# Reordered accumulation and evacuation of the edge sums, batched column-register loads, finer waits, and the sorted-window path enabled by its test

A Trainium2 kernel in raw Bass, reviewed for correctness before it was run.

## The reference

~~~python
import numpy as np
import jax
import jax.numpy as jnp
def _softmax(x, axis=-1):
    return jax.nn.softmax(x, axis=axis)
def _gelu(x):
    return jax.nn.gelu(x, approximate=True)
def _silu(x):
    return jax.nn.silu(x)
def _sigmoid(x):
    return jax.nn.sigmoid(x)
def _layernorm(x, axis=-1, eps=1e-05):
    m = jnp.mean(x, axis=axis, keepdims=True)
    v = jnp.var(x, axis=axis, keepdims=True)
    return (x - m) / jnp.sqrt(v + eps)
def _scatter_add(tgt, idx, src, axis=0):
    return tgt.at[idx].add(src)
def _segment_sum(src, seg, n):
    return jax.ops.segment_sum(src, seg, n)
kernel_name = 'mk_gnn_resnorm_d2_gnn_r32_443ba5'
def setup_inputs(seed: int=0):
    np.random.seed(seed)
    _w = jnp.asarray
    def _rec_inputs():
        import jax
        import jax.numpy as jnp
        _gk = jax.random.key(seed)
        x = -0.0006008 + 1.001 * jax.random.normal(jax.random.fold_in(_gk, 1), (3125, 128), jnp.float32)
        src = jax.random.randint(jax.random.fold_in(_gk, 2), (50000,), 0, 3125, jnp.int32)
        dst = jnp.minimum((3125 * jax.random.uniform(jax.random.fold_in(_gk, 3), (50000,)) ** 2.0).astype(jnp.int32), 99999)
        _o = jnp.argsort(dst, stable=True)
        src = src[_o]
        dst = dst[_o]
        edge_type_4 = jax.random.randint(jax.random.fold_in(_gk, 13), (50000,), 0, 4, jnp.int32)
        edge_weight = jax.random.uniform(jax.random.fold_in(_gk, 14), (50000,), jnp.float32, 0.0, 0.999996)
        return (x, src, dst, edge_type_4, edge_weight)
    x, src, dst, edge_type_4, edge_weight = _rec_inputs()
    def _L0_gnn_setup():
        import jax, jax.numpy as jnp
        import numpy as np
        NUM_RELATIONS = 4
        N_NODES = 625
        N_EDGES = 10000
        F_IN = 128
        HID = 128
        EMB = 128
        def _rgcn_conv(x, src, dst, edge_type, edge_weight, W, root, bias):
            xj = x[src]
            m = jnp.zeros((xj.shape[0], W.shape[2]), dtype=x.dtype)
            for r in range(W.shape[0]):
                mask = (edge_type == r).astype(x.dtype)[:, None]
                m = m + mask * (xj @ W[r])
            m = m * edge_weight[:, None]
            out = jax.ops.segment_sum(m, dst, num_segments=x.shape[0])
            return out + x @ root + bias
        key = jax.random.key(seed)
        ks = jax.random.split(key, 10)
        return {'x': jax.random.normal(ks[0], (N_NODES, F_IN), dtype=jnp.float32), 'edge_index': jax.random.randint(ks[1], (2, N_EDGES), 0, N_NODES, dtype=jnp.int64 if jax.config.jax_enable_x64 else jnp.int32).astype(jnp.int32), 'edge_type': jax.random.randint(ks[2], (N_EDGES,), 0, NUM_RELATIONS).astype(jnp.int32), 'edge_weight': jax.random.uniform(ks[3], (N_EDGES,), dtype=jnp.float32), 'W1': jax.random.normal(ks[4], (NUM_RELATIONS, F_IN, HID), dtype=jnp.float32) * 0.05, 'root1': jax.random.normal(ks[5], (F_IN, HID), dtype=jnp.float32) * 0.05, 'b1': jax.random.normal(ks[6], (HID,), dtype=jnp.float32) * 0.05, 'W2': jax.random.normal(ks[7], (NUM_RELATIONS, HID, EMB), dtype=jnp.float32) * 0.05, 'root2': jax.random.normal(ks[8], (HID, EMB), dtype=jnp.float32) * 0.05, 'b2': jax.random.normal(ks[9], (EMB,), dtype=jnp.float32) * 0.05}
    _L0_gnn_all = _L0_gnn_setup()
    _L0_gnn_in = {k: v for k, v in _L0_gnn_all.items() if k in ('W1', 'root1', 'b1', 'W2', 'root2', 'b2')}
    del _L0_gnn_all
    def _L1_gnn_setup():
        import jax, jax.numpy as jnp
        import numpy as np
        N_NODES = 50000
        N_EDGES = 20000
        H_DIM = 128
        key = jax.random.key(seed)
        k1, k2, k3, k4 = jax.random.split(key, 4)
        node_feat = jax.random.normal(k1, (N_NODES, H_DIM), dtype=jnp.float32)
        src = jax.random.randint(k2, (N_EDGES,), 0, N_NODES, dtype=jnp.int64)
        dst = jax.random.randint(k3, (N_EDGES,), 0, N_NODES, dtype=jnp.int64)
        limit = np.sqrt(6.0 / (2 * H_DIM + H_DIM)).astype(np.float32)
        W = jax.random.uniform(k4, (2 * H_DIM, H_DIM), minval=-limit, maxval=limit, dtype=jnp.float32)
        b = jnp.zeros((H_DIM,), dtype=jnp.float32)
        return {'node_feat': node_feat, 'src': src, 'dst': dst, 'W': W, 'b': b}
    _L1_gnn_all = _L1_gnn_setup()
    _L1_gnn_in = {k: v for k, v in _L1_gnn_all.items() if k in ('W', 'b')}
    del _L1_gnn_all
    return {'x': x, 'src': src, 'dst': dst, 'edge_type_4': edge_type_4, 'edge_weight': edge_weight, 'L0_gnn_W1': _L0_gnn_in['W1'], 'L0_gnn_root1': _L0_gnn_in['root1'], 'L0_gnn_b1': _L0_gnn_in['b1'], 'L0_gnn_W2': _L0_gnn_in['W2'], 'L0_gnn_root2': _L0_gnn_in['root2'], 'L0_gnn_b2': _L0_gnn_in['b2'], 'L1_gnn_W': _L1_gnn_in['W'], 'L1_gnn_b': _L1_gnn_in['b']}
def reference(x, src, dst, edge_type_4, edge_weight, L0_gnn_W1, L0_gnn_root1, L0_gnn_b1, L0_gnn_W2, L0_gnn_root2, L0_gnn_b2, L1_gnn_W, L1_gnn_b):
    import jax
    import jax.numpy as jnp
    def _L0_gnn_ref(x, edge_index, edge_type, edge_weight, W1, root1, b1, W2, root2, b2):
        import jax, jax.numpy as jnp
        import numpy as np
        NUM_RELATIONS = 4
        N_NODES = 625
        N_EDGES = 10000
        F_IN = 128
        HID = 128
        EMB = 128
        def _rgcn_conv(x, src, dst, edge_type, edge_weight, W, root, bias):
            xj = x[src]
            m = jnp.zeros((xj.shape[0], W.shape[2]), dtype=x.dtype)
            for r in range(W.shape[0]):
                mask = (edge_type == r).astype(x.dtype)[:, None]
                m = m + mask * (xj @ W[r])
            m = m * edge_weight[:, None]
            out = jax.ops.segment_sum(m, dst, num_segments=x.shape[0])
            return out + x @ root + bias
        src, dst = (edge_index[0], edge_index[1])
        ew = (edge_weight - edge_weight.min()) / (edge_weight.max() - edge_weight.min() + 1e-08)
        h = jax.nn.relu(_rgcn_conv(x, src, dst, edge_type, ew, W1, root1, b1))
        h = _rgcn_conv(h, src, dst, edge_type, ew, W2, root2, b2)
        return h
    def _L1_gnn_ref(node_feat, src, dst, W, b):
        import jax, jax.numpy as jnp
        import numpy as np
        N_NODES = 50000
        N_EDGES = 20000
        H_DIM = 128
        msg = jnp.concatenate([node_feat[src], node_feat[dst]], axis=-1)
        edge_feat = msg @ W + b
        agg = jax.ops.segment_sum(edge_feat, dst, num_segments=node_feat.shape[0])
        return jax.nn.sigmoid(agg) + jax.nn.softplus(node_feat)
    edge_index = jnp.stack([src, dst])
    x = _layernorm(x + _L0_gnn_ref(x, edge_index, edge_type_4, edge_weight, L0_gnn_W1, L0_gnn_root1, L0_gnn_b1, L0_gnn_W2, L0_gnn_root2, L0_gnn_b2), axis=-1)
    x = _layernorm(x + _L1_gnn_ref(x, src, dst, L1_gnn_W, L1_gnn_b), axis=-1)
    return x
_drawn_inputs = setup_inputs
def setup_inputs(seed=0):
    import zlib
    import numpy as np
    out = dict(_drawn_inputs(seed))
    spreads = {'L1_gnn_b': (0.0, 0.1)}
    factors = {}
    for name, (base, spread) in spreads.items():
        noise = np.random.default_rng([zlib.crc32(name.encode()), seed]).standard_normal(out[name].shape)
        drawn = base * np.exp(spread * noise) if base else spread * noise
        out[name] = jnp.asarray(drawn.astype(out[name].dtype))
    for name, factor in factors.items():
        out[name] = (out[name] * factor).astype(out[name].dtype)
    return out
~~~

## The kernel before

This version passed the check below.

~~~python
import numpy as np
import concourse.bass as bass
from concourse import mybir
from contextlib import ExitStack
N_NODES, FEAT, N_EDGES, RELS = 3125, 128, 50000, 4
P = 128
BLOCKS = -(-N_NODES // P)
NP = BLOCKS * P
TILES = -(-N_EDGES // P)
LAST_EDGES = N_EDGES - (TILES - 1) * P
U = 17
ITERS = TILES // U
HALVES = [(0, 9), (9, U)]
assert ITERS * U == TILES
BANK = 512
WIN = 64
STRIDE = BANK - WIN
BANKS = -(-N_NODES // STRIDE)
DEG = BANKS * BANK
ALLN = BANKS * STRIDE
GROUPS = -(-BLOCKS // 4)
STAGES = 4
EPS = 1e-5
def group_blocks(g):
    return min(4, BLOCKS - 4 * g)
def build(nc, x, srcs, dsts, types, weights, w1, root1, b1, w2, root2, b2, w3, b3, out):
    fp32, bf16, i32 = mybir.dt.float32, mybir.dt.bfloat16, mybir.dt.int32
    ALU, ACT, AX = mybir.AluOpType, mybir.ActivationFunctionType, mybir.AxisListType
    tables = [nc.dram_tensor(f"table{n}", (NP, RELS * FEAT if n < 2 else FEAT), fp32, kind="Internal").ap()
              for n in range(3)]
    rows = [t.rearrange("n (r f) -> (n r) f", f=FEAT) for t in tables[:2]] + [tables[2]]
    with ExitStack() as ctx:
        def sb(name, shape, dt=fp32):
            return ctx.enter_context(nc.sbuf_tensor(name, shape, dt))
        def sem(name):
            return ctx.enter_context(nc.semaphore(name))
        x_nm = sb("x_nm", [P, BLOCKS, FEAT])
        src_i = sb("src_i", [P, TILES], i32)
        dst_i = sb("dst_i", [P, TILES], i32)
        typ_i = sb("typ_i", [P, TILES], i32)
        ew = sb("ew", [P, TILES])
        wall = [sb(f"wall{n}", [P, RELS, FEAT]) for n in range(2)]
        root = [sb(f"root{n}", [P, FEAT]) for n in range(2)]
        bias = [sb(f"bias{n}", [P, 1]) for n in range(2)]
        wtop = sb("wtop", [P, FEAT])
        wbot = sb("wbot", [P, FEAT])
        b3row = sb("b3row", [8, FEAT])
        iota = sb("iota", [P, ALLN])
        part = sb("part", [P, 1])
        ident = sb("ident", [P, P])
        ones_row = sb("ones_row", [1, P])
        zeros = sb("zeros", [P, BANK], bf16)
        row_sel = sb("row_sel", [8, BANKS, P])
        bank_col = sb("bank_col", [P, BANKS, 8], bf16)
        eps = sb("eps", [P, 1])
        dst_f = sb("dst_f", [P, TILES])
        base_f = sb("base_f", [P, TILES])
        rel_f = sb("rel_f", [P, TILES])
        bank_f = sb("bank_f", [P, TILES])
        idx12 = sb("idx12", [P, TILES], i32)
        w12 = sb("w12", [P, TILES])
        w3m = sb("w3m", [P, TILES])
        col_i = sb("col_i", [1, TILES], i32)
        deg_col_i = sb("deg_col_i", [1, TILES], i32)
        col_t = sb("col_t", [1, TILES])
        ext = sb("ext", [P, 4])
        ext_all = sb("ext_all", [P, 4])
        scale2 = sb("scale2", [P, 2])
        ok_f = sb("ok_f", [1, 2])
        ok_i = sb("ok_i", [1, 1], i32)
        idx_slot = sb("idx_slot", [P, U], i32)
        msg = sb("msg", [P, U, FEAT])
        sel = sb("sel", [P, U, WIN])
        deg_sel = sb("deg_sel", [P, U, WIN], bf16)
        deg_bank = sb("deg_bank", [P, U, 8], bf16)
        wide_sel = sb("wide_sel", [P, 2, ALLN])
        wide_deg = sb("wide_deg", [P, 2, ALLN], bf16)
        stage = sb("stage", [P, STAGES, BANK])
        x_t = sb("x_t", [P, NP])
        h_t = sb("h_t", [P, NP])
        z_t = sb("z_t", [P, NP])
        x2_nm = sb("x2_nm", [P, BLOCKS, FEAT])
        x2_t = sb("x2_t", [P, NP])
        u_nm = x_nm
        deg_sb = sb("deg_sb", [8, BANK])
        b3_sel = sb("b3_sel", [8, BANKS, FEAT])
        deg_x = sb("deg_x", [P, BANKS, BANK])
        shared = sb("shared", [P, BANKS - 1, WIN])
        shared2 = sb("shared2", [P, BANKS - 1, WIN])
        stats = sb("stats", [P, BLOCKS, 6])
        mv = sb("mv", [P, BLOCKS, 2])
        rstd = sb("rstd", [P, BLOCKS])
        nmr = sb("nmr", [P, BLOCKS])
        ps = ctx.enter_context(nc.psum_tensor("ps", [P, 8 * BANK], fp32))
        acc = ps[:, 0:BANKS * BANK].rearrange("p (j c) -> p j c", c=BANK)
        def tail_of(t):
            return t[:, 0:ALLN].rearrange("p (j c) -> p j c", c=STRIDE)[:, 1:BANKS, 0:WIN]
        s_ld_x, s_ld_e, s_ld_w = sem("s_ld_x"), sem("s_ld_e"), sem("s_ld_w")
        s_clear, s_const, s_order = sem("s_clear"), sem("s_const"), sem("s_order")
        s_dstf, s_base_mm, s_ext, s_ext_all, s_edges = (
            sem("s_dstf"), sem("s_base_mm"), sem("s_ext"), sem("s_ext_all"), sem("s_edges"))
        s_xt_mm, s_xt = sem("s_xt_mm"), sem("s_xt")
        s_tab_mm, s_tab_sb = sem("s_tab_mm"), sem("s_tab_sb")
        s_tab_out = [sem(f"s_tab_out{n}") for n in range(STAGES)]
        s_idx, s_gate = sem("s_idx"), sem("s_gate")
        s_msg = [sem(f"s_msg{k}") for k in range(U)]
        s_sel, s_deg_sel, s_used = sem("s_sel"), sem("s_deg_sel"), sem("s_used")
        s_sum = sem("s_sum")
        s_deg, s_b3, s_deg_mm, s_deg_b = sem("s_deg"), sem("s_b3"), sem("s_deg_mm"), sem("s_deg_b")
        s_h_act, s_h_dve = sem("s_h_act"), sem("s_h_dve")
        s_z, s_zn, s_stat, s_std, s_rstd, s_x2 = (
            sem("s_z"), sem("s_zn"), sem("s_stat"), sem("s_std"), sem("s_rstd"), sem("s_x2"))
        s_x2t_mm, s_x2t, s_dx, s_sp, s_u = sem("s_x2t_mm"), sem("s_x2t"), sem("s_dx"), sem("s_sp"), sem("s_u")
        s_ov, s_sig, s_sn, s_stat2, s_std2, s_rstd2, s_y, s_out = (
            sem("s_ov"), sem("s_sig"), sem("s_sn"), sem("s_stat2"), sem("s_std2"), sem("s_rstd2"),
            sem("s_y"), sem("s_out"))
        block = ctx.enter_context(nc.Block())
        FIRST_PIECE = [0, BLOCKS, 2 * BLOCKS, 2 * BLOCKS + GROUPS]
        BATCHES = [(0, 16), (16, BLOCKS)]
        def batch_of(b):
            return next(n for n, (lo, hi) in enumerate(BATCHES) if lo <= b < hi)
        def table_done(layer, slot):
            return 16 * len([n for n in range(FIRST_PIECE[layer + 1]) if n % STAGES == slot])
        @block.sync
        def _(sp):
            sp.dma_start(dst_i[:, :], dsts).then_inc(s_ld_e, 16)
            sp.dma_start(x_nm[:, :, :], x.rearrange("(b p) f -> p b f", p=P)).then_inc(s_ld_x, 16)
            sp.dma_start(wall[0][:, :, :], w1.rearrange("r i o -> i r o")).then_inc(s_ld_w, 16)
            sp.dma_start(root[0][:, :], root1).then_inc(s_ld_w, 16)
            sp.dma_start(bias[0][:, :], b1.rearrange("(f a) -> f a", a=1)).then_inc(s_ld_w, 16)
            sp.dma_start(wall[1][:, :, :], w2.rearrange("r i o -> i r o")).then_inc(s_ld_w, 16)
            sp.dma_start(root[1][:, :], root2).then_inc(s_ld_w, 16)
            sp.dma_start(bias[1][:, :], b2.rearrange("(f a) -> f a", a=1)).then_inc(s_ld_w, 16)
            sp.dma_start(wtop[:, :], w3[0:FEAT, :]).then_inc(s_ld_w, 16)
            sp.dma_start(wbot[:, :], w3[FEAT:2 * FEAT, :]).then_inc(s_ld_w, 16)
            sp.dma_start(b3row[:, :], b3.rearrange("(a f) -> a f", a=1).to_broadcast([8, FEAT])).then_inc(s_ld_w, 16)
            for layer in range(3):
                for n in range(FIRST_PIECE[layer], FIRST_PIECE[layer + 1]):
                    sp.wait_ge(s_tab_sb, n + 1)
                    b = n - FIRST_PIECE[layer]
                    if layer < 2:
                        dest, piece = tables[layer][b * P:(b + 1) * P, :], stage[:, n % STAGES, :]
                    else:
                        k = group_blocks(b)
                        dest = tables[2][4 * b * P:(4 * b + k) * P, :].rearrange("(q p) f -> p q f", p=P)
                        piece = stage[:, n % STAGES, 0:k * FEAT].rearrange("p (q f) -> p q f", f=FEAT)
                    sp.dma_start(dest, piece).then_inc(s_tab_out[n % STAGES], 16)
            count = 0
            for g in range(GROUPS):
                sp.wait_ge(s_y, min(4 * g + 4, BLOCKS))
                full = [b for b in range(4 * g, 4 * g + group_blocks(g)) if (b + 1) * P <= N_NODES]
                if full:
                    lo, hi = full[0], full[-1] + 1
                    sp.dma_start(out[lo * P:hi * P, :].rearrange("(b p) f -> p b f", p=P),
                                 x2_nm[:, lo:hi, :]).then_inc(s_out, 16)
                    count += 1
                if len(full) < group_blocks(g):
                    sp.dma_start(out[(BLOCKS - 1) * P:N_NODES, :],
                                 x2_nm[0:N_NODES - (BLOCKS - 1) * P, BLOCKS - 1, :]).then_inc(s_out, 16)
                    count += 1
            sp.wait_ge(s_out, 16 * count)
        @block.gpsimd
        def _(pool):
            nc.gpsimd.memset(ident[:, :], 0.0).then_inc(s_clear, 1)
            nc.gpsimd.memset(row_sel[:, :, :], 0.0).then_inc(s_clear, 1)
            nc.gpsimd.iota(iota[:, :], [[1, ALLN]], base=0, channel_multiplier=0,
                           allow_small_or_imprecise_dtypes=True).then_inc(s_const, 1)
            nc.gpsimd.iota(part[:, :], [[0, 1]], base=0, channel_multiplier=1,
                           allow_small_or_imprecise_dtypes=True).then_inc(s_const, 1)
            pool.wait_ge(s_clear, 2)
            nc.gpsimd.affine_select(out=ident[:, :], in_=ident[:, :], compare_op=ALU.not_equal, fill=1.0,
                                    base=0, pattern=[[-1, P]], channel_multiplier=1).then_inc(s_const, 1)
            nc.gpsimd.affine_select(out=row_sel[:, :, :], in_=row_sel[:, :, :], compare_op=ALU.not_equal,
                                    fill=1.0, base=0, pattern=[[-1, BANKS], [0, P]],
                                    channel_multiplier=1).then_inc(s_const, 1)
            pool.wait_ge(s_ext, 4)
            nc.gpsimd.partition_all_reduce(ext_all[:, :], ext[:, :], P, bass.bass_isa.ReduceOp.max)\
                .then_inc(s_ext_all, 1)
            for layer in range(3):
                for n in range(STAGES):
                    pool.wait_ge(s_tab_out[n], table_done(layer, n))
                with pool.Fori(0, ITERS) as i:
                    for half, (lo, hi) in enumerate(HALVES):
                        pool.wait_ge(s_idx, 2 * i + (2 * ITERS * layer + half + 1))
                        pool.sem_inc(s_gate, 1)
                        for k in range(lo, hi):
                            pool.indirect_dma_start(
                                msg[:, k, :], None, rows[layer],
                                bass.IndirectOffsetOnAxis(idx_slot[:, k:k + 1], 0)).then_inc(s_msg[k], 16)
        @block.scalar
        def _(act):
            act.dma_start(src_i[:, :], srcs).then_inc(s_ld_e, 16)
            act.dma_start(typ_i[:, :], types).then_inc(s_ld_e, 16)
            act.dma_start(ew[:, :], weights).then_inc(s_ld_e, 16)
            def table_pieces(layer):
                for n in range(FIRST_PIECE[layer], FIRST_PIECE[layer + 1]):
                    act.wait_ge(s_tab_mm, n + 1)
                    if n >= STAGES:
                        act.wait_ge(s_tab_out[n % STAGES], 16 * (n // STAGES))
                    width = BANK if layer < 2 else group_blocks(n - FIRST_PIECE[layer]) * FEAT
                    bank = BANKS if n % 2 == 0 else 0
                    nc.scalar.copy(stage[:, n % STAGES, 0:width], ps[:, bank * BANK:bank * BANK + width])\
                        .then_inc(s_tab_sb, 1)
            def indices(layer, lo_iter, hi_iter):
                table = idx12 if layer < 2 else src_i
                with act.Fori(lo_iter, hi_iter) as i:
                    for lo, hi in HALVES:
                        act.wait_ge(s_used, U * i + (U * ITERS * layer + hi))
                        nc.scalar.copy(idx_slot[:, lo:hi], table[:, bass.ds(U * i + lo, hi - lo)])\
                            .then_inc(s_idx, 1)
            for g in range(GROUPS):
                act.wait_ge(s_xt_mm, g + 1)
                w = group_blocks(g) * P
                nc.scalar.copy(x_t[:, g * BANK:g * BANK + w], ps[:, g * BANK:g * BANK + w]).then_inc(s_xt, 1)
            table_pieces(0)
            act.wait_ge(s_edges, 1)
            indices(0, 0, ITERS)
            for j in range(BANKS):
                act.wait_ge(s_sum, j + 1)
                lo = 0 if j == 0 else WIN
                nc.scalar.activation(h_t[:, j * STRIDE + lo:(j + 1) * STRIDE], acc[:, j, lo:STRIDE],
                                     ACT.Relu, bias=bias[0][:, 0:1]).then_inc(s_h_act, 1)
            table_pieces(1)
            for j in range(BANKS):
                act.wait_ge(s_deg_mm, j + 1)
                nc.scalar.copy(deg_x[:, j, :], acc[:, j, :]).then_inc(s_deg_b, 1)
            indices(1, 0, ITERS)
            for n, (lo, hi) in enumerate(BATCHES):
                act.wait_ge(s_stat, n + 1)
                nc.scalar.activation(rstd[:, lo:hi], mv[:, lo:hi, 1], ACT.Sqrt, bias=eps[:, 0:1]).then_inc(s_std, 1)
                act.wait_ge(s_rstd, n + 1)
                for b in range(lo, hi):
                    nc.scalar.activation(x2_nm[:, b, :], ps[:, b * P:(b + 1) * P], ACT.Identity,
                                         bias=nmr[:, b:b + 1], scale=rstd[:, b:b + 1]).then_inc(s_x2, 1)
            table_pieces(2)
            indices(2, 0, 2)
            act.wait_ge(s_x2, BLOCKS)
            nc.scalar.activation(u_nm[:, :, :], x2_nm[:, :, :], ACT.Exp).then_inc(s_sp, 1)
            act.wait_ge(s_sp, 1)
            nc.scalar.activation(u_nm[:, :, :], u_nm[:, :, :], ACT.Ln, bias=1.0).then_inc(s_sp, 1)
            indices(2, 2, ITERS)
            for j in range(BANKS):
                act.wait_ge(s_sum, 2 * BANKS + j + 1)
                lo = 0 if j == 0 else WIN
                nc.scalar.activation(z_t[:, j * STRIDE + lo:(j + 1) * STRIDE], acc[:, j, lo:STRIDE],
                                     ACT.Sigmoid).then_inc(s_sig, 1)
            act.wait_ge(s_ov, 1)
            nc.scalar.activation(tail_of(z_t), shared2[:, :, :], ACT.Sigmoid).then_inc(s_sig, 1)
            for n, (lo, hi) in enumerate(BATCHES):
                act.wait_ge(s_stat2, n + 1)
                nc.scalar.activation(rstd[:, lo:hi], mv[:, lo:hi, 1], ACT.Sqrt, bias=eps[:, 0:1]).then_inc(s_std2, 1)
                act.wait_ge(s_rstd2, n + 1)
                for b in range(lo, hi):
                    nc.scalar.activation(x2_nm[:, b, :], u_nm[:, b, :], ACT.Identity,
                                         bias=nmr[:, b:b + 1], scale=rstd[:, b:b + 1]).then_inc(s_y, 1)
        @block.vector
        def _(dve):
            chain = [0]
            def link(ins):
                chain[0] += 1
                ins.then_inc(s_order, 1)
                dve.wait_ge(s_order, chain[0])
            V = nc.vector
            V.memset(ones_row[:, :], 1.0).then_inc(s_const, 1)
            V.memset(zeros[:, :], 0.0).then_inc(s_const, 1)
            V.memset(eps[:, :], EPS).then_inc(s_const, 1)
            link(V.memset(bank_col[:, :, :], 0.0))
            V.memset(bank_col[:, :, :].rearrange("p a b -> p (a b)")[:, 0:8 * BANKS:9], 1.0).then_inc(s_const, 1)
            V.memset(h_t[:, ALLN:NP], 0.0).then_inc(s_const, 1)
            V.memset(z_t[:, ALLN:NP], 0.0).then_inc(s_const, 1)
            V.memset(w3m[:, :], 1.0).then_inc(s_const, 1)
            dve.wait_ge(s_ld_e, 64)
            V.tensor_copy(dst_f[:, :], dst_i[:, :]).then_inc(s_dstf, 1)
            link(V.scalar_tensor_tensor(idx12[:, :], src_i[:, :], float(RELS), typ_i[:, :], ALU.mult, ALU.add))
            V.reduce_max(ext[:, 0:1], ew[:, :], axis=AX.X).then_inc(s_ext, 1)
            V.tensor_reduce(ext[:, 1:2], ew[:, :], AX.X, ALU.min, negate=True).then_inc(s_ext, 1)
            dve.wait_ge(s_base_mm, 1)
            link(V.tensor_copy(base_f[:, :], ps[:, DEG:DEG + TILES]))
            link(V.tensor_tensor(rel_f[:, :], dst_f[:, :], base_f[:, :], ALU.subtract))
            V.reduce_max(ext[:, 2:3], rel_f[:, :], axis=AX.X).then_inc(s_ext, 1)
            V.tensor_reduce(ext[:, 3:4], rel_f[:, :], AX.X, ALU.min, negate=True).then_inc(s_ext, 1)
            link(V.tensor_single_scalar(bank_f[:, :], base_f[:, :], float(STRIDE), ALU.is_ge))
            for j in range(2, BANKS):
                link(V.scalar_tensor_tensor(bank_f[:, :], base_f[:, :], float(STRIDE * j), bank_f[:, :],
                                            ALU.is_ge, ALU.add))
            V.scalar_tensor_tensor(col_i[:, :], bank_f[0:1, :], float(WIN), base_f[0:1, :], ALU.mult, ALU.add)\
                .then_inc(s_edges, 1)
            link(V.scalar_tensor_tensor(col_t[:, :], bank_f[0:1, :], -float(STRIDE), base_f[0:1, :],
                                        ALU.mult, ALU.add))
            V.tensor_scalar_add(deg_col_i[:, :], col_t[:, :], float(DEG)).then_inc(s_edges, 1)
            dve.wait_ge(s_const, 11)
            link(V.tensor_single_scalar(w3m[:, TILES - 1:TILES], part[:, :], float(LAST_EDGES), ALU.is_lt))
            dve.wait_ge(s_ext_all, 1)
            link(V.tensor_tensor(scale2[:, 0:1], ext_all[:, 0:1], ext_all[:, 1:2], ALU.add))
            link(V.tensor_scalar_add(scale2[:, 0:1], scale2[:, 0:1], 1e-8))
            link(V.reciprocal(scale2[:, 1:2], scale2[:, 0:1]))
            link(V.tensor_scalar(w12[:, :], ew[:, :], ext_all[:, 1:2], scale2[:, 1:2], ALU.add, ALU.mult))
            link(V.tensor_tensor(w12[:, TILES - 1:TILES], w12[:, TILES - 1:TILES], w3m[:, TILES - 1:TILES],
                                 ALU.mult))
            link(V.tensor_single_scalar(ok_f[:, 0:1], ext_all[0:1, 2:3], -1.0, ALU.is_lt))
            link(V.tensor_single_scalar(ok_f[:, 1:2], ext_all[0:1, 3:4], 0.0, ALU.is_le))
            link(V.tensor_tensor(ok_i[:, :], ok_f[:, 0:1], ok_f[:, 1:2], ALU.mult))
            dve.wait_ge(s_ld_w, 144)
            V.tensor_tensor(b3_sel[:, :, :], row_sel[:, :, :],
                            b3row[:, :].unsqueeze(1).to_broadcast([8, BANKS, FEAT]), ALU.mult).then_inc(s_b3, 1)
            V.engine_nop().then_inc(s_edges, 1)
            sorted_flag = dve.value_load(ok_i[0:1, 0:1], min_val=0, max_val=1)
            def selections(layer):
                w = w12 if layer < 2 else w3m
                tiles_before = U * ITERS * layer
                with dve.If(sorted_flag == 1):
                    with dve.Fori(0, ITERS) as i:
                        for lo, hi in HALVES:
                            dve.wait_ge(s_used, U * i + (tiles_before + hi))
                            for k in range(lo, hi):
                                rel = rel_f[:, bass.ds(U * i + k, 1)]
                                V.tensor_scalar(sel[:, k, :], iota[:, 0:WIN], rel, w[:, bass.ds(U * i + k, 1)],
                                                ALU.is_equal, ALU.mult).then_inc(s_sel, 1)
                                if layer == 0:
                                    V.tensor_scalar(deg_sel[:, k, :], iota[:, 0:WIN], rel,
                                                    w3m[:, bass.ds(U * i + k, 1)],
                                                    ALU.is_equal, ALU.mult).then_inc(s_deg_sel, 1)
                                    V.tensor_scalar(deg_bank[:, k, :], iota[:, 0:8],
                                                    bank_f[:, bass.ds(U * i + k, 1)], None,
                                                    ALU.is_equal).then_inc(s_deg_sel, 1)
                with dve.Else():
                    with dve.Fori(0, ITERS) as i:
                        for k in range(U):
                            done = k if k == 0 else k - 1
                            dve.wait_ge(s_used, U * i + (tiles_before + U + done))
                            dst = dst_f[:, bass.ds(U * i + k, 1)]
                            V.tensor_scalar(wide_sel[:, k % 2, :], iota[:, :], dst, w[:, bass.ds(U * i + k, 1)],
                                            ALU.is_equal, ALU.mult).then_inc(s_sel, 1)
                            if layer == 0:
                                V.tensor_scalar(wide_deg[:, k % 2, :], iota[:, :], dst,
                                                w3m[:, bass.ds(U * i + k, 1)],
                                                ALU.is_equal, ALU.mult).then_inc(s_deg_sel, 2)
            selections(0)
            dve.wait_ge(s_h_act, BANKS)
            link(V.tensor_scalar(shared[:, :, :], acc[:, 0:BANKS - 1, STRIDE:BANK], bias[0][:, 0:1], None, ALU.add))
            link(V.tensor_tensor(shared2[:, :, :], acc[:, 1:BANKS, 0:WIN], shared[:, :, :], ALU.add))
            V.tensor_scalar(tail_of(h_t), shared2[:, :, :], 0.0, None, ALU.max).then_inc(s_h_dve, 1)
            V.tensor_copy(deg_sb[:, :], ps[0:8, DEG:DEG + BANK]).then_inc(s_deg, 1)
            selections(1)
            for j in range(BANKS):
                dve.wait_ge(s_sum, BANKS + j + 1)
                c = slice(j * STRIDE, (j + 1) * STRIDE)
                link(V.scalar_tensor_tensor(z_t[:, c], acc[:, j, 0:STRIDE], bias[1][:, 0:1], x_t[:, c],
                                            ALU.add, ALU.add))
            V.tensor_tensor(tail_of(z_t), acc[:, 0:BANKS - 1, STRIDE:BANK], tail_of(z_t), ALU.add).then_inc(s_z, 1)
            for n, (lo, hi) in enumerate(BATCHES):
                for b in range(lo, hi):
                    if b % 4 == 0:
                        dve.wait_ge(s_zn, b // 4 + 1)
                    last = V.bn_stats(stats[:, b, :], ps[:, b * P:(b + 1) * P])
                    if b < hi - 1:
                        last.then_inc(s_order, 1)
                        chain[0] += 1
                link(last)
                for b in range(lo, hi):
                    last = V.bn_aggr(mv[:, b, :], stats[:, b, :])
                    if b < hi - 1:
                        last.then_inc(s_order, 1)
                        chain[0] += 1
                last.then_inc(s_stat, 1)
            for n, (lo, hi) in enumerate(BATCHES):
                dve.wait_ge(s_std, n + 1)
                link(V.reciprocal(rstd[:, lo:hi], rstd[:, lo:hi]))
                V.scalar_tensor_tensor(nmr[:, lo:hi], mv[:, lo:hi, 0], -1.0, rstd[:, lo:hi],
                                       ALU.mult, ALU.mult).then_inc(s_rstd, 1)
            for g in range(GROUPS):
                dve.wait_ge(s_x2t_mm, g + 1)
                w = group_blocks(g) * P
                V.tensor_copy(x2_t[:, g * BANK:g * BANK + w], ps[:, g * BANK:g * BANK + w]).then_inc(s_x2t, 1)
            dve.wait_ge(s_deg_b, BANKS)
            dve.wait_ge(s_x2t, GROUPS)
            for j in range(BANKS):
                V.tensor_tensor(deg_x[:, j, :], deg_x[:, j, :], x2_t[:, j * STRIDE:j * STRIDE + BANK],
                                ALU.mult).then_inc(s_dx, 1)
            dve.wait_ge(s_x2, BLOCKS)
            selections(2)
            dve.wait_ge(s_sp, 2)
            link(V.tensor_tensor(u_nm[:, :, :], u_nm[:, :, :], x2_nm[:, :, :], ALU.add))
            dve.wait_ge(s_sig, BANKS)
            link(V.tensor_copy(shared[:, :, :], acc[:, 0:BANKS - 1, STRIDE:BANK]))
            V.tensor_tensor(shared2[:, :, :], acc[:, 1:BANKS, 0:WIN], shared[:, :, :], ALU.add).then_inc(s_ov, 1)
            for n, (lo, hi) in enumerate(BATCHES):
                for b in range(lo, hi):
                    if b % 4 == 0:
                        dve.wait_ge(s_sn, b // 4 + 1)
                        e = b + group_blocks(b // 4)
                        link(V.tensor_tensor(u_nm[:, b:e, :], ps[:, b * P:e * P].rearrange("p (b f) -> p b f", f=P),
                                             u_nm[:, b:e, :], ALU.add))
                    last = V.bn_stats(stats[:, b, :], u_nm[:, b, :])
                    if b < hi - 1:
                        last.then_inc(s_order, 1)
                        chain[0] += 1
                link(last)
                for b in range(lo, hi):
                    last = V.bn_aggr(mv[:, b, :], stats[:, b, :])
                    if b < hi - 1:
                        last.then_inc(s_order, 1)
                        chain[0] += 1
                last.then_inc(s_stat2, 1)
            for n, (lo, hi) in enumerate(BATCHES):
                dve.wait_ge(s_std2, n + 1)
                link(V.reciprocal(rstd[:, lo:hi], rstd[:, lo:hi]))
                V.scalar_tensor_tensor(nmr[:, lo:hi], mv[:, lo:hi, 0], -1.0, rstd[:, lo:hi],
                                       ALU.mult, ALU.mult).then_inc(s_rstd2, 1)
        @block.tensor
        def _(pe):
            T = nc.tensor
            def table(layer, source, weight):
                for n in range(FIRST_PIECE[layer], FIRST_PIECE[layer + 1]):
                    if n >= 2:
                        pe.wait_ge(s_tab_sb, n - 1)
                    bank = BANKS if n % 2 == 0 else 0
                    b = n - FIRST_PIECE[layer]
                    if layer < 2:
                        last = T.matmul(ps[:, bank * BANK:(bank + 1) * BANK], source[:, b * P:(b + 1) * P],
                                        weight, start=True, stop=True)
                    else:
                        for q in range(group_blocks(b)):
                            c = bank * BANK + q * FEAT
                            last = T.matmul(ps[:, c:c + FEAT], source[:, (4 * b + q) * P:(4 * b + q + 1) * P],
                                            weight, start=True, stop=True)
                    last.then_inc(s_tab_mm, 1)
            def clear(j, rows=P):
                T.matmul(ps[0:rows, j * BANK:(j + 1) * BANK], zeros[:, 0:rows], zeros[:, :], start=True, stop=False,
                         skip_group_check=True)
            def close(j, rows=P):
                return T.matmul(ps[0:rows, j * BANK:(j + 1) * BANK], zeros[:, 0:rows], zeros[:, :], start=False,
                                stop=True, skip_group_check=True)
            def transposes(source, done, ready=None):
                for g in range(GROUPS):
                    for b in range(4 * g, 4 * g + group_blocks(g)):
                        if ready:
                            ready(b)
                        last = T.transpose(ps[:, b * P:(b + 1) * P], source(b), ident[:, :])
                    last.then_inc(done, 1)
            pe.sem_inc(s_used, U)
            pe.wait_ge(s_const, 11)
            pe.wait_ge(s_dstf, 1)
            T.matmul(ps[:, DEG:DEG + TILES], ones_row[:, :], dst_f[0:1, :], start=True, stop=True)\
                .then_inc(s_base_mm, 1)
            pe.wait_ge(s_ld_x, 16)
            transposes(lambda b: x_nm[:, b, :], s_xt_mm)
            pe.wait_ge(s_ld_w, 144)
            pe.wait_ge(s_edges, 2)
            pe.wait_ge(s_xt, GROUPS)
            table(0, x_t, wall[0][:, :, :].rearrange("p r f -> p (r f)"))
            pe.wait_ge(s_edges, 3)
            sorted_flag = pe.value_load(ok_i[0:1, 0:1], min_val=0, max_val=1)
            def sums(layer):
                tiles_before = U * ITERS * layer
                with pe.If(sorted_flag == 1):
                    with pe.Fori(0, ITERS) as i:
                        for k in range(U):
                            pe.wait_ge(s_msg[k], 16 * i + 16 * (ITERS * layer + 1))
                            pe.wait_ge(s_sel, U * i + (tiles_before + k + 1))
                            c = pe.value_load(col_i[0:1, bass.ds(U * i + k, 1)], min_val=0, max_val=BANKS * BANK - WIN)
                            last = T.matmul(ps[:, bass.ds(c, WIN)], msg[:, k, :], sel[:, k, :],
                                            start=False, stop=False, skip_group_check=True)
                            if layer == 0:
                                pe.wait_ge(s_deg_sel, 2 * U * i + 2 * (k + 1))
                                c = pe.value_load(deg_col_i[0:1, bass.ds(U * i + k, 1)],
                                                  min_val=DEG, max_val=8 * BANK - WIN)
                                last = T.matmul(ps[0:8, bass.ds(c, WIN)], deg_bank[:, k, :], deg_sel[:, k, :],
                                                start=False, stop=False, skip_group_check=True)
                            last.then_inc(s_used, 1)
                with pe.Else():
                    with pe.Fori(0, ITERS) as i:
                        for k in range(U):
                            pe.wait_ge(s_msg[k], 16 * i + 16 * (ITERS * layer + 1))
                            pe.wait_ge(s_sel, U * i + (tiles_before + k + 1))
                            if layer == 0:
                                pe.wait_ge(s_deg_sel, 2 * U * i + 2 * (k + 1))
                            for j in range(BANKS):
                                c = slice(j * STRIDE, (j + 1) * STRIDE)
                                last = T.matmul(acc[:, j, 0:STRIDE], msg[:, k, :], wide_sel[:, k % 2, c],
                                                start=False, stop=False, skip_group_check=True)
                                if layer == 0:
                                    last = T.matmul(ps[0:8, DEG:DEG + STRIDE], bank_col[:, j, :],
                                                    wide_deg[:, k % 2, c],
                                                    start=False, stop=False, skip_group_check=True)
                            last.then_inc(s_used, 1)
            def root_terms(layer, source):
                for j in range(BANKS):
                    T.matmul(acc[:, j, 0:STRIDE], root[layer][:, :], source[:, j * STRIDE:(j + 1) * STRIDE],
                             start=False, stop=False, skip_group_check=True)
                    close(j).then_inc(s_sum, 1)
            pe.wait_ge(s_tab_sb, FIRST_PIECE[1])
            for j in range(BANKS):
                clear(j)
            clear(BANKS, 8)
            sums(0)
            close(BANKS, 8)
            root_terms(0, x_t)
            pe.wait_ge(s_h_act, BANKS)
            pe.wait_ge(s_h_dve, 1)
            pe.wait_ge(s_deg, 1)
            table(1, h_t, wall[1][:, :, :].rearrange("p r f -> p (r f)"))
            pe.wait_ge(s_tab_sb, FIRST_PIECE[2])
            for j in range(BANKS):
                T.matmul(acc[:, j, :], row_sel[:, j, :], deg_sb[:, :], start=True, stop=True).then_inc(s_deg_mm, 1)
            for j in range(BANKS):
                pe.wait_ge(s_deg_b, j + 1)
                clear(j)
            sums(1)
            root_terms(1, h_t)
            pe.wait_ge(s_z, 1)
            transposes(lambda b: z_t[:, b * P:(b + 1) * P], s_zn)
            transposes(lambda b: x2_nm[:, b, :], s_x2t_mm,
                       lambda b: pe.wait_ge(s_x2, min(4 * (b // 4) + 4, BLOCKS)) if b % 4 == 0 else None)
            pe.wait_ge(s_x2t, GROUPS)
            table(2, x2_t, wtop[:, :])
            pe.wait_ge(s_tab_sb, FIRST_PIECE[3])
            pe.wait_ge(s_b3, 1)
            for j in range(BANKS):
                pe.wait_ge(s_dx, j + 1)
                T.matmul(acc[:, j, :], b3_sel[:, j, :], deg_sb[:, :], start=True, stop=False, skip_group_check=True)
                T.matmul(acc[:, j, :], wbot[:, :], deg_x[:, j, :], start=False, stop=False, skip_group_check=True)
            sums(2)
            for j in range(BANKS):
                close(j).then_inc(s_sum, 1)
            pe.wait_ge(s_sig, BANKS + 1)
            transposes(lambda b: z_t[:, b * P:(b + 1) * P], s_sn)
def edges_by_tile(a):
    return np.ascontiguousarray(np.pad(np.asarray(a), (0, TILES * P - N_EDGES), mode="edge").reshape(TILES, P).T)
def kernel(x, src, dst, edge_type_4, edge_weight, L0_gnn_W1, L0_gnn_root1, L0_gnn_b1, L0_gnn_W2, L0_gnn_root2,
           L0_gnn_b2, L1_gnn_W, L1_gnn_b):
    import concourse.bacc as bacc
    from concourse.bass_utils import run_bass_kernel_spmd
    laid = {
        "x": np.pad(np.asarray(x), ((0, NP - N_NODES), (0, 0))),
        "src": edges_by_tile(src), "dst": edges_by_tile(dst),
        "types": edges_by_tile(edge_type_4), "weights": edges_by_tile(edge_weight),
        "w1": L0_gnn_W1, "root1": L0_gnn_root1, "b1": L0_gnn_b1,
        "w2": L0_gnn_W2, "root2": L0_gnn_root2, "b2": L0_gnn_b2, "w3": L1_gnn_W, "b3": L1_gnn_b,
    }
    nc = bacc.Bacc("TRN2", target_bir_lowering=False, num_devices=1)
    arrays, args = {}, []
    for name, a in laid.items():
        a = np.ascontiguousarray(a)
        arrays[f"in_{name}"] = a
        args.append(nc.dram_tensor(f"in_{name}", a.shape, mybir.dt.from_np(a.dtype), kind="ExternalInput").ap())
    args.append(nc.dram_tensor("out_y", (N_NODES, FEAT), mybir.dt.float32, kind="ExternalOutput").ap())
    build(nc, *args)
    r = run_bass_kernel_spmd(nc, [arrays], core_ids=[0])
    return r.results[0]["out_y"]
~~~

## The change

The change lets the narrow-window path run whenever every tile of edges spans fewer than `WIN` destinations. TensorE fetches the window columns half an iteration at a time instead of one load per matmul. Root terms are accumulated before the edge sums, so that they overlap the gathers. VectorE combines the overlapping bank tails first, ScalarE then evacuates the banks, and the next table starts as soon as its own blocks are ready.

~~~diff
--- before.py
+++ after.py
@@ -104,9 +104,9 @@
         s_tab_out = [sem(f"s_tab_out{n}") for n in range(STAGES)]
         s_idx, s_gate = sem("s_idx"), sem("s_gate")
         s_msg = [sem(f"s_msg{k}") for k in range(U)]
         s_sel, s_deg_sel, s_used = sem("s_sel"), sem("s_deg_sel"), sem("s_used")
-        s_sum = sem("s_sum")
+        s_sum, s_deg_sum = sem("s_sum"), sem("s_deg_sum")
         s_deg, s_b3, s_deg_mm, s_deg_b = sem("s_deg"), sem("s_b3"), sem("s_deg_mm"), sem("s_deg_b")
         s_h_act, s_h_dve = sem("s_h_act"), sem("s_h_dve")
         s_z, s_zn, s_stat, s_std, s_rstd, s_x2 = (
             sem("s_z"), sem("s_zn"), sem("s_stat"), sem("s_std"), sem("s_rstd"), sem("s_x2"))
@@ -214,10 +214,10 @@
                 nc.scalar.copy(x_t[:, g * BANK:g * BANK + w], ps[:, g * BANK:g * BANK + w]).then_inc(s_xt, 1)
             table_pieces(0)
             act.wait_ge(s_edges, 1)
             indices(0, 0, ITERS)
-            for j in range(BANKS):
-                act.wait_ge(s_sum, j + 1)
+            act.wait_ge(s_h_dve, 1)
+            for j in range(BANKS):
                 lo = 0 if j == 0 else WIN
                 nc.scalar.activation(h_t[:, j * STRIDE + lo:(j + 1) * STRIDE], acc[:, j, lo:STRIDE],
                                      ACT.Relu, bias=bias[0][:, 0:1]).then_inc(s_h_act, 1)
             table_pieces(1)
@@ -238,14 +238,13 @@
             nc.scalar.activation(u_nm[:, :, :], x2_nm[:, :, :], ACT.Exp).then_inc(s_sp, 1)
             act.wait_ge(s_sp, 1)
             nc.scalar.activation(u_nm[:, :, :], u_nm[:, :, :], ACT.Ln, bias=1.0).then_inc(s_sp, 1)
             indices(2, 2, ITERS)
-            for j in range(BANKS):
-                act.wait_ge(s_sum, 2 * BANKS + j + 1)
+            act.wait_ge(s_ov, 1)
+            for j in range(BANKS):
                 lo = 0 if j == 0 else WIN
                 nc.scalar.activation(z_t[:, j * STRIDE + lo:(j + 1) * STRIDE], acc[:, j, lo:STRIDE],
                                      ACT.Sigmoid).then_inc(s_sig, 1)
-            act.wait_ge(s_ov, 1)
             nc.scalar.activation(tail_of(z_t), shared2[:, :, :], ACT.Sigmoid).then_inc(s_sig, 1)
             for n, (lo, hi) in enumerate(BATCHES):
                 act.wait_ge(s_stat2, n + 1)
                 nc.scalar.activation(rstd[:, lo:hi], mv[:, lo:hi, 1], ACT.Sqrt, bias=eps[:, 0:1]).then_inc(s_std2, 1)
@@ -296,9 +295,9 @@
             link(V.reciprocal(scale2[:, 1:2], scale2[:, 0:1]))
             link(V.tensor_scalar(w12[:, :], ew[:, :], ext_all[:, 1:2], scale2[:, 1:2], ALU.add, ALU.mult))
             link(V.tensor_tensor(w12[:, TILES - 1:TILES], w12[:, TILES - 1:TILES], w3m[:, TILES - 1:TILES],
                                  ALU.mult))
-            link(V.tensor_single_scalar(ok_f[:, 0:1], ext_all[0:1, 2:3], -1.0, ALU.is_lt))
+            link(V.tensor_single_scalar(ok_f[:, 0:1], ext_all[0:1, 2:3], float(WIN), ALU.is_lt))
             link(V.tensor_single_scalar(ok_f[:, 1:2], ext_all[0:1, 3:4], 0.0, ALU.is_le))
             link(V.tensor_tensor(ok_i[:, :], ok_f[:, 0:1], ok_f[:, 1:2], ALU.mult))
             dve.wait_ge(s_ld_w, 144)
             V.tensor_tensor(b3_sel[:, :, :], row_sel[:, :, :],
@@ -335,12 +334,14 @@
                                 V.tensor_scalar(wide_deg[:, k % 2, :], iota[:, :], dst,
                                                 w3m[:, bass.ds(U * i + k, 1)],
                                                 ALU.is_equal, ALU.mult).then_inc(s_deg_sel, 2)
             selections(0)
-            dve.wait_ge(s_h_act, BANKS)
+            dve.wait_ge(s_sum, BANKS)
             link(V.tensor_scalar(shared[:, :, :], acc[:, 0:BANKS - 1, STRIDE:BANK], bias[0][:, 0:1], None, ALU.add))
-            link(V.tensor_tensor(shared2[:, :, :], acc[:, 1:BANKS, 0:WIN], shared[:, :, :], ALU.add))
+            V.tensor_tensor(shared2[:, :, :], acc[:, 1:BANKS, 0:WIN], shared[:, :, :], ALU.add).then_inc(s_h_dve, 1)
+            dve.wait_ge(s_h_dve, 1)
             V.tensor_scalar(tail_of(h_t), shared2[:, :, :], 0.0, None, ALU.max).then_inc(s_h_dve, 1)
+            dve.wait_ge(s_deg_sum, 1)
             V.tensor_copy(deg_sb[:, :], ps[0:8, DEG:DEG + BANK]).then_inc(s_deg, 1)
             selections(1)
             for j in range(BANKS):
                 dve.wait_ge(s_sum, BANKS + j + 1)
@@ -380,9 +381,9 @@
             dve.wait_ge(s_x2, BLOCKS)
             selections(2)
             dve.wait_ge(s_sp, 2)
             link(V.tensor_tensor(u_nm[:, :, :], u_nm[:, :, :], x2_nm[:, :, :], ALU.add))
-            dve.wait_ge(s_sig, BANKS)
+            dve.wait_ge(s_sum, 3 * BANKS)
             link(V.tensor_copy(shared[:, :, :], acc[:, 0:BANKS - 1, STRIDE:BANK]))
             V.tensor_tensor(shared2[:, :, :], acc[:, 1:BANKS, 0:WIN], shared[:, :, :], ALU.add).then_inc(s_ov, 1)
             for n, (lo, hi) in enumerate(BATCHES):
                 for b in range(lo, hi):
@@ -409,14 +410,15 @@
                                        ALU.mult, ALU.mult).then_inc(s_rstd2, 1)
         @block.tensor
         def _(pe):
             T = nc.tensor
-            def table(layer, source, weight):
+            def table(layer, source, weight, ready=lambda b: None):
                 for n in range(FIRST_PIECE[layer], FIRST_PIECE[layer + 1]):
                     if n >= 2:
                         pe.wait_ge(s_tab_sb, n - 1)
                     bank = BANKS if n % 2 == 0 else 0
                     b = n - FIRST_PIECE[layer]
+                    ready(b)
                     if layer < 2:
                         last = T.matmul(ps[:, bank * BANK:(bank + 1) * BANK], source[:, b * P:(b + 1) * P],
                                         weight, start=True, stop=True)
                     else:
@@ -446,29 +448,36 @@
             pe.wait_ge(s_ld_x, 16)
             transposes(lambda b: x_nm[:, b, :], s_xt_mm)
             pe.wait_ge(s_ld_w, 144)
             pe.wait_ge(s_edges, 2)
-            pe.wait_ge(s_xt, GROUPS)
-            table(0, x_t, wall[0][:, :, :].rearrange("p r f -> p (r f)"))
+            table(0, x_t, wall[0][:, :, :].rearrange("p r f -> p (r f)"),
+                  lambda b: pe.wait_ge(s_xt, b // 4 + 1))
             pe.wait_ge(s_edges, 3)
             sorted_flag = pe.value_load(ok_i[0:1, 0:1], min_val=0, max_val=1)
+            def registers(values, least, most):
+                return nc.values_load_multi_w_load_instructions(
+                    values, engines=[mybir.EngineType.PE], min_val=least, max_val=most,
+                    skip_runtime_bounds_check_because="worked out from destinations, which are nodes")[1]
             def sums(layer):
                 tiles_before = U * ITERS * layer
                 with pe.If(sorted_flag == 1):
                     with pe.Fori(0, ITERS) as i:
-                        for k in range(U):
-                            pe.wait_ge(s_msg[k], 16 * i + 16 * (ITERS * layer + 1))
-                            pe.wait_ge(s_sel, U * i + (tiles_before + k + 1))
-                            c = pe.value_load(col_i[0:1, bass.ds(U * i + k, 1)], min_val=0, max_val=BANKS * BANK - WIN)
-                            last = T.matmul(ps[:, bass.ds(c, WIN)], msg[:, k, :], sel[:, k, :],
-                                            start=False, stop=False, skip_group_check=True)
+                        for lo, hi in HALVES:
+                            cols = registers(col_i[0:1, bass.ds(U * i + lo, hi - lo)], 0, BANKS * BANK - WIN)
                             if layer == 0:
-                                pe.wait_ge(s_deg_sel, 2 * U * i + 2 * (k + 1))
-                                c = pe.value_load(deg_col_i[0:1, bass.ds(U * i + k, 1)],
-                                                  min_val=DEG, max_val=8 * BANK - WIN)
-                                last = T.matmul(ps[0:8, bass.ds(c, WIN)], deg_bank[:, k, :], deg_sel[:, k, :],
+                                deg_cols = registers(deg_col_i[0:1, bass.ds(U * i + lo, hi - lo)],
+                                                     DEG, 8 * BANK - WIN)
+                            for k in range(lo, hi):
+                                pe.wait_ge(s_msg[k], 16 * i + 16 * (ITERS * layer + 1))
+                                pe.wait_ge(s_sel, U * i + (tiles_before + k + 1))
+                                last = T.matmul(ps[:, bass.ds(cols[k - lo], WIN)], msg[:, k, :], sel[:, k, :],
                                                 start=False, stop=False, skip_group_check=True)
-                            last.then_inc(s_used, 1)
+                                if layer == 0:
+                                    pe.wait_ge(s_deg_sel, 2 * U * i + 2 * (k + 1))
+                                    last = T.matmul(ps[0:8, bass.ds(deg_cols[k - lo], WIN)], deg_bank[:, k, :],
+                                                    deg_sel[:, k, :], start=False, stop=False,
+                                                    skip_group_check=True)
+                                last.then_inc(s_used, 1)
                 with pe.Else():
                     with pe.Fori(0, ITERS) as i:
                         for k in range(U):
                             pe.wait_ge(s_msg[k], 16 * i + 16 * (ITERS * layer + 1))
@@ -487,28 +496,32 @@
             def root_terms(layer, source):
                 for j in range(BANKS):
                     T.matmul(acc[:, j, 0:STRIDE], root[layer][:, :], source[:, j * STRIDE:(j + 1) * STRIDE],
                              start=False, stop=False, skip_group_check=True)
+            def close_sums():
+                for j in range(BANKS):
                     close(j).then_inc(s_sum, 1)
             pe.wait_ge(s_tab_sb, FIRST_PIECE[1])
             for j in range(BANKS):
                 clear(j)
             clear(BANKS, 8)
+            root_terms(0, x_t)
             sums(0)
-            close(BANKS, 8)
-            root_terms(0, x_t)
-            pe.wait_ge(s_h_act, BANKS)
-            pe.wait_ge(s_h_dve, 1)
+            close_sums()
+            close(BANKS, 8).then_inc(s_deg_sum, 1)
+            pe.wait_ge(s_h_dve, 2)
             pe.wait_ge(s_deg, 1)
-            table(1, h_t, wall[1][:, :, :].rearrange("p r f -> p (r f)"))
+            table(1, h_t, wall[1][:, :, :].rearrange("p r f -> p (r f)"),
+                  lambda b: pe.wait_ge(s_h_act, min(((b + 1) * P - 1) // STRIDE + 1, BANKS)))
             pe.wait_ge(s_tab_sb, FIRST_PIECE[2])
             for j in range(BANKS):
                 T.matmul(acc[:, j, :], row_sel[:, j, :], deg_sb[:, :], start=True, stop=True).then_inc(s_deg_mm, 1)
             for j in range(BANKS):
                 pe.wait_ge(s_deg_b, j + 1)
                 clear(j)
+            root_terms(1, h_t)
             sums(1)
-            root_terms(1, h_t)
+            close_sums()
             pe.wait_ge(s_z, 1)
             transposes(lambda b: z_t[:, b * P:(b + 1) * P], s_zn)
             transposes(lambda b: x2_nm[:, b, :], s_x2t_mm,
                        lambda b: pe.wait_ge(s_x2, min(4 * (b // 4) + 4, BLOCKS)) if b % 4 == 0 else None)
@@ -520,10 +533,9 @@
                 pe.wait_ge(s_dx, j + 1)
                 T.matmul(acc[:, j, :], b3_sel[:, j, :], deg_sb[:, :], start=True, stop=False, skip_group_check=True)
                 T.matmul(acc[:, j, :], wbot[:, :], deg_x[:, j, :], start=False, stop=False, skip_group_check=True)
             sums(2)
-            for j in range(BANKS):
-                close(j).then_inc(s_sum, 1)
+            close_sums()
             pe.wait_ge(s_sig, BANKS + 1)
             transposes(lambda b: z_t[:, b * P:(b + 1) * P], s_sn)
 def edges_by_tile(a):
     return np.ascontiguousarray(np.pad(np.asarray(a), (0, TILES * P - N_EDGES), mode="edge").reshape(TILES, P).T)
~~~

## The check

The check is the build for the chip, then a run in the instruction-level simulator with its race detector on. The run must end, and the outputs must be finite and agree with the reference within bounds. The ways it can end:

A. it passes
B. a data race: two accesses to the same memory (SBUF, PSUM or DRAM) that nothing orders, a PSUM bank conflict among them
C. a semaphore race: a wait that different increments can meet, or an increment or clear that is not ordered with a wait and can change what the wait sees
D. deadlock or hang: instructions wait on each other for ever, whether the build finds the cycle, the simulator stops, or the run times out
E. NaN or inf turns up in an output or on the way
F. wrong values: finite, but they differ from the reference by more than the check allows
G. a read of memory that was never written or still holds another tile's data, or an access out of bounds
H. the build refuses the kernel: no space, an operand or instruction that the hardware rules do not allow, or a check of the builder such as low-precision accumulation
I. the chip stops the program with an error

## The review, before the run

**Path selection.** The old test `ext_all[0:1, 2:3]` < -1.0 could never hold, so the passing run used the wide `Else` path. The new bound is `float(WIN)`. Destinations are sorted with density 50000/(2·sqrt(3125·d)) edges per node, which is at least about 8. A 128-edge tile therefore spans at most about 16 to 25 nodes, below 64. The minimum `rel_f` is 0, so both flags are 1 and the window path runs now.

**Window arithmetic.**
- `col_i` = base + 64·bank = 512·bank + local, with local ≤ 447. The window ends at column 510 or earlier, inside one bank.
- `deg_col_i` = 3584 + local stays in bank 7.
- In layers 0 and 2, columns 448..511 are folded into the next bank through `shared`/`shared2`. In layer 2, `deg_x` multiplies `x2_t[j*448 : j*448+512]`, which ends at 3200 = NP for j = 6.

**Window-path counts.**
- `s_sel` rises once per tile. `s_deg_sel` rises twice, and the wait is `2*U*i + 2*(k+1)`.
- `s_used` starts at 17 and rises once per tile, on the last matmul. Half 0 of iteration 1 waits for 26, which is tiles 0..8 finished. Layer 1 starts at 400 of a total of 408.
- `sel`, `deg_sel`, `msg` and `idx_slot` are all rewritten behind this count.

**Root terms moved.** Every bank gets `clear(j)` with `start=True` over all 512 columns first. `root_terms` and the sums use `start=False`, and nothing in between clears the bits. `x_t` is complete because `table(0)` ends on `s_xt` ≥ 7. `h_t` is complete because TensorE waits `s_h_dve` ≥ 2 and `table(1)` ends on `s_h_act` ≥ min(8, 7) = 7.

**Layer 0 evacuation.**
- `close_sums()` brings `s_sum` to 7, and VectorE waits for `BANKS`.
- VectorE's two PSUM reads end before `s_h_dve` reaches 1, and ScalarE starts its Relus only then. The two engines never share a bank.
- VectorE's remaining PSUM read is bank 7, behind `s_deg_sum`.
- `tail_of(h_t)` (448j..448j+63, j = 1..6) and the Relu slices (from 448j+64) are now written concurrently. They are disjoint byte for byte.
- RAW on `shared2` is covered by `dve.wait_ge(s_h_dve, 1)`.

**Table 1.** TensorE waits `s_h_dve` ≥ 2 and `s_deg` ≥ 1. Piece 25 writes bank 0 after `s_h_act` ≥ 1, so bank 0's Relu is done. Piece 26 writes bank 7 after the degree copy. Block b waits for bank ((b+1)·128−1)//448, which covers every column it reads. Later pieces are paced by `s_tab_sb`.

**Table 0.** Piece 0 goes to bank 7, whose base read precedes `s_edges` ≥ 2. Piece 1 goes to bank 0 after `s_xt` ≥ 1. Piece 2 needs `s_tab_sb` ≥ 1, which follows all seven x copies on ScalarE.

**Layer 2.** VectorE waits for `3 * BANKS` = 21, which is exactly the total of `s_sum`. ScalarE's sigmoids follow `s_ov`. TensorE waits for `s_sig` = 8, seven slices plus the tail. The old order was ScalarE then VectorE and is now reversed; by these waits there is no cycle. VectorE's reuse of `shared2` is ordered through `s_h_dve` ≥ 2, TensorE and `s_sum`.

**Semaphores.** Each changed one has a single in-order producer: `s_h_dve` and `s_ov` VectorE, `s_h_act`, `s_sig` and `s_xt` ScalarE, `s_sum` and `s_deg_sum` TensorE. There are 68 in all, against the 256 that the Trainium skill's overview gives.

**Uninitialised reads and numerics.** Every `sel` slot is written before its matmul. The padded 48 edges of the last tile get weight 0 over finite messages. The bf16 one-hots are exact, and fp32 summation order changes only slightly.

**Least trusted place.** `values_load_multi_w_load_instructions` loads 9 and 8 values, with up to 18 live registers in layer 0. A limit on registers or on its arguments would be a build refusal. The indices fit (17·22+9+8 = 391) and `s_edges` orders the reads. Second is the interleaved `h_t` writing, should the race detector use bounding ranges instead of exact patterns.

A 80%, B 7%, C 1%, D 2%, E 1%, F 2%, G 1%, H 5%, I 1%

Forecast: A

## The result

The version passed the check.

## Which parts matter

Each of these was run through the same check:

- the change without its part at lines 339 to 384 (from `dve.wait_ge(s_h_act, BANKS)`) of the kernel before: deadlocked ("DeadlockException: Deadlock detected! / simulate(): machine quiescent with 16 timeline(s) still parked — deadlock: /   core 0 I-114: parked on SemWait { wait: SyncWait { sync_type: semaphore, id: 114, ant_name: Some("s_tab_sb"), wait_mode: sem_ge_imm, wait_value: Some(26), wait_reg: None }, receive_overhead_ns: 0 }")
- the change without its part at lines 496 to 525 (from `sums(0)`) of the kernel before: deadlocked ("DeadlockException: Deadlock detected! / simulate(): machine quiescent with 16 timeline(s) still parked — deadlock: /   core 0 I-114: parked on SemWait { wait: SyncWait { sync_type: semaphore, id: 114, ant_name: Some("s_tab_sb"), wait_mode: sem_ge_imm, wait_value: Some(26), wait_reg: None }, receive_overhead_ns: 0 }")

## Why

The full change passed the build, the simulator and the race detector. Two runs with a part left out deadlocked. They show that neither VectorE's part nor TensorE's part of the new order of PSUM evacuation can be left out while the rest is applied.

**VectorE first, then ScalarE (layer 0).** The chain in the passing version has no cycle:
- TensorE runs `close_sums()`, which brings `s_sum` to 7.
- VectorE passes `dve.wait_ge(s_sum, BANKS)`, reads both sides of each bank boundary, and raises `s_h_dve` to 1.
- ScalarE passes `act.wait_ge(s_h_dve, 1)`, runs seven Relus, and raises `s_h_act` to 7.

**Run without the VectorE part (339 to 384).** ScalarE's program has `act.wait_ge(s_h_dve, 1)` before the Relus. VectorE's old program has `dve.wait_ge(s_h_act, BANKS)` before its only `s_h_dve` increment. Each waits ahead of the increment the other needs.

The printed timeline agrees. It is parked on `s_tab_sb` at 26. `FIRST_PIECE[1]` is 25, so the 25 layer 0 copies were done, and copy 26 sits in `table_pieces(1)`, after the Relus in ScalarE's code. The other parked timelines are not printed.

**Run without the TensorE part (496 to 525).** By the line range, `close_sums` stays defined and `root_terms` no longer closes, while the calls of `close_sums()` are gone. The first `s_sum` increment is then the old loop after `sums(2)`. Ahead of it TensorE waits at `pe.wait_ge(s_h_act, BANKS)`. ScalarE's Relus wait for `s_h_dve`, and VectorE waits for `s_sum` before raising it.

`close(BANKS, 8)` also lost its `s_deg_sum` increment, which alone would stop VectorE before `s_deg`. The same parked line fits either block, so the tool text does not separate them.

**Places only the pass covers:**
- `h_t` has two writers. Relu slices start at 448j+64 for j ≥ 1, and the tails cover 448j to 448j+63. The detector accepted this as disjoint.
- Table 1 waits `s_h_dve` ≥ 2, so the tails are complete, and block b waits for the last bank its columns touch. The wait for `s_deg` stands behind the tail write as well, since VectorE raises `s_deg` on a later instruction; a wait for 1 was not run.
- `dve.wait_ge(s_h_dve, 1)` orders the write and read of `shared2`. Removing it leaves a same-engine read-after-write with no wait (not run).
- `dve.wait_ge(s_deg_sum, 1)` is needed because `close(BANKS, 8)` now follows `close_sums()`, so `s_sum` at 7 no longer covers bank 7 (removal not run).
- Root terms may come before the sums because `clear(j)` writes each whole bank with `start=True` and every later matmul there uses `start=False` until the close.
- In layer 2, `3 * BANKS` is 21, the exact total of `s_sum` over three calls of `close_sums()`.

**Window path.** Column 512·bank + local, with local at most 447, ends at 510, inside one bank. The sorted draw has about 8 edges per node or more, so a 128-edge tile should span far fewer than 64 nodes and the flag should be 1. This is arithmetic on the inputs; no printed output shows which branch ran. The build accepted the batched register loads.

No run isolates the window test, the register loads, the table waits or the position of the root terms, and no timing is shown.

## On a chip

The Trainium skill's page on PSUM says that two engines on one bank and quadrant at once raise an error on the chip, reads against reads included. By the code, the layer 0 and layer 2 evacuations are kept apart by `s_h_dve` and `s_ov`. No chip run is shown, so this separation, the matmuls at register-held columns and any speed gain stay untested there.

## The review in hindsight

The forecast of A was right. The deciding step was the layer 0 trace: `close_sums()` brings `s_sum` to 7, VectorE's two reads end before `s_h_dve` reaches 1, and ScalarE starts only then. That covers the deadlock and the bank conflict together, and the two reduced runs failed in just this handshake. For layer 2 it checked the total of 21 and stated that the reversed order has no cycle, which also held.

It was right to compute the range of the tail and Relu slices of `h_t` instead of trusting that they differ, and to name bounding ranges as a possible objection of the detector. The pass closed that, and it closed the worry that the build would refuse the register loads.

One link is thin: the degree read is settled in half a sentence, "behind `s_deg_sum`". The reason that wait is needed, the close of bank 7 now following the closes counted by `s_sum`, is not spelled out.

## What to carry to other kernels

When a change reverses which of two engines drains a buffer first, write down each engine's wait and its increment in code order, and check that no increment stands behind a wait that, directly or through the other engines, needs that same increment. Both runs here that kept half of the old handshake deadlocked. When an increment moves from one helper to another, recount the semaphore's total against every consumer and check that each place that lost the increment calls the new helper. The parked instruction a tool prints may be only a downstream waiter: here two different omissions gave the same line.
